# A change to a kernel

A Trainium2 kernel in raw Bass. Each change is traced through the code before it is run; then its result is given, and at the end why.

## The inputs

From the reference program:

~~~python
kernel_name = 'mk_conv_attn_hybrid_d2_conv_nchw2048_r4_cdaf0f'
~~~

The reference program's inputs, by name, type and shape:

~~~text
x: float32 [8, 512, 16, 16]
L0_conv_cfc_w: float32 [512, 3]
L0_conv_bn_w: float32 [512]
L0_conv_bn_b: float32 [512]
L1_attn_w_q: float32 [512, 512]
L1_attn_w_k: float32 [512, 512]
L1_attn_w_v: float32 [512, 512]
L1_attn_w_o: float32 [512, 512]
L1_ffn_gate_w: float32 [8, 512]
L1_ffn_wg: float32 [8, 512, 256]
L1_ffn_wu: float32 [8, 512, 256]
L1_ffn_wd: float32 [8, 256, 512]
L1_ffn_sg: float32 [512, 512]
L1_ffn_su: float32 [512, 512]
L1_ffn_sd: float32 [512, 512]
~~~

## The kernel

This version passes the check below. Parts that the changes do not touch are left out, as marked.

~~~python
from contextlib import ExitStack
import numpy as np
import concourse.bass as bass
from concourse import mybir
B, C, S = 8, 512, 256
NH, D = 16, 32
E, I = 8, 256
IS = 512
P = 128
CB = C // P
TT = S // P
NT = B * TT
# ... lines 13 to 20 left out
NTILES = (2 * B * S + E * (P - 1)) // P
# ... lines 22 to 25 left out
fp32r = mybir.dt.float32r
fp16 = mybir.dt.float16
i32 = mybir.dt.int32
u32 = mybir.dt.uint32
# ... lines 30 to 51 stand in the diff
        self.base = 0
    def up(self):
        self.n += 1
        return self.value()
    def value(self):
        return self.n + self.base
    def enter(self, turn, per):
        self.start, self.per = self.n, per
        self.base = turn * per
    def leave(self, turns):
        assert self.n - self.start == self.per, (self.n - self.start, self.per)
        self.n += (turns - 1) * self.per
        self.base = 0
def layer_kernel(nc, x, params, wqkvo, gate, ws, wgu, wd, out):
    ctx = ExitStack()
    with ctx:
        def sb(name, shape, dt=fp32, scope=ctx):
            return scope.enter_context(nc.sbuf_tensor(name, shape, dt))
        x2_rows = nc.dram_tensor("x2_rows", [B * S, C], fp32, kind="Internal").ap()
        x2_cols = nc.dram_tensor("x2_cols", [B * P, CB * S], fp32, kind="Internal").ap()
# ... lines 72 to 74 left out
        ones = sb("ones", [P, P])
        before = sb("before", [P, P])
        iota_f = sb("iota_f", [P, P])
        token_f = sb("token_f", [P, 2 * NT])
        maxes = sb("maxes", [P, NT, 8])
        topi = sb("topi", [P, NT, 8])
        w12 = sb("w12", [P, 2, NT])
        slots = sb("slots", [P, 2 * NT], u32)
        ids = sb("ids", [P, NTILES], u32)
        tile_expert = sb("tile_expert", [1, NTILES], u32)
        a_scope = ExitStack()
        sw_h = sb("sw_h", [P, 3, CB * C], fp32r, a_scope)
        sw_l = sb("sw_l", [P, 3, CB * C], fp32r, a_scope)
# ... lines 88 to 94 stand in the diff
        kT = sb("kT", [P, CB, S], fp32, a_scope)
        v = sb("v", [P, TT, C], fp32, a_scope)
        probs = sb("probs", [P, 4, 2 * 384], fp32, a_scope)
        rden = sb("rden", [P, S], fp32, a_scope)
        att = sb("att", [P, S], fp32, a_scope)
# ... lines 100 to 105 stand in the diff
        idx8 = sb("idx8", [P, TT, 8], u32, a_scope)
        mean_var = sb("mean_var", [P, TT, 2], fp32, a_scope)
        bn6 = sb("bn6", [P, TT, 6], fp32, a_scope)
        var_eps = sb("var_eps", [P, TT], fp32, a_scope)
# ... lines 110 to 137 left out
        es = sb("es", [P, I])
        eh = sb("eh", [P, I])
        ehT = sb("ehT", [P, I])
        yo = sb("yo", [P, 3, C])
# ... lines 142 to 156 stand in the diff
        masked = sb("masked", [P, 2 * NT, E], fp32, b_scope)
        cmp = sb("cmp", [P, E, NT], fp32, b_scope)
        cmp8 = sb("cmp8", [P, 2, E, E], fp32, b_scope)
        s8 = sb("s8", [P, 4, E], fp32, b_scope)
        te = sb("te", [1, NTILES, E], fp32, b_scope)
        te_f = sb("te_f", [1, NTILES], fp32, b_scope)
        ex = sb("ex", [P, 4, NT], fp32, b_scope)
# ... lines 164 to 171 left out
        PS = [scores[:, i, :] for i in range(4)]
        PS += [ctx.enter_context(nc.psum_tensor(f"PS{i}", [P, 512], fp32))[:, :] for i in range(4, 8)]
        score_bank, od_bank, ring_bank = PS[0:4], PS[4], PS[5:8]
        gu_bank, dn_bank = PS[0:2], PS[2:4]
        route_bank, ids_bank = PS[4], PS[5]
# ... lines 177 to 185 left out
        dve_step, pool_step, act_step = sem("dve_step"), sem("pool_step"), sem("act_step")
# ... lines 187 to 194 left out
        var1_ready, rstd1_ready, var2_ready, rstd2_ready = (
            sem("var1_ready"), sem("rstd1_ready"), sem("var2_ready"), sem("rstd2_ready"))
        xn_ready, xt_h_done, x2_ready = sem("xn_ready"), sem("xt_h_done"), sem("x2_ready")
        ring_full = [sem(f"ring_full{k}") for k in range(RING)]
        ring_free = [sem(f"ring_free{k}") for k in range(RING)]
        scores_full, tanh_done, exp_done, mask_done = (
# ... lines 201 to 203 left out
        x2_stored, x2T_stored = sem("x2_stored"), sem("x2T_stored")
        attention_over = sem("attention_over")
        wgu_loaded, wd_loaded = sem("wgu_loaded"), sem("wd_loaded")
        xc_loaded, xb_h_done, xb_l_done = sem("xc_loaded"), sem("xb_h_done"), sem("xb_l_done")
        gu_full, silu_done, h_done, hh_done, hl_done = (
            sem("gu_full"), sem("silu_done"), sem("h_done"), sem("hh_done"), sem("hl_done"))
        dn_full, dn_free = sem("dn_full"), sem("dn_free")
        chosen_ready, prefix_full, gap_exp = (
            sem("chosen_ready"), sem("prefix_full"), sem("gap_exp"))
        onehot_ready, ids_full, ids_ready, experts_ready = (
            sem("onehot_ready"), sem("ids_full"), sem("ids_ready"), sem("experts_ready"))
# ... lines 215 to 225 left out
        def stand_alone(eng):
            eng.sem_inc(wait_carrier, 1)
        def tile_at(b, tt):
            return at(T, b)[:, tt * C:(tt + 1) * C]
        def filled(part, item, s):
            k, used = ring(part, item, s)
            return ring_full[k], used + 1
        def emptied(part, item, s):
            k, used = ring(part, item, s)
            return ring_free[k], used + 1
# ... lines 236 to 243 left out
        def _(sp):
# ... lines 245 to 247 left out
            for k in range(NW):
                if k >= 3:
                    sp.wait_ge(wlo_done, k - 2)
                sp.dma_start(stage[:, k % 3, :], chunk_of(k, wqkvo, ws)).then_inc(stage_loaded[k % 3], 16)
            def store_x2(b):
                sp.wait_ge(x2_ready, b + 1)
                sp.dma_start(x2_rows[bass.ds(b * S, S), :].rearrange("(t p) c -> p t c", p=P),
                             x2[:, :].rearrange("p (t c) -> p t c", t=TT)).then_inc(x2_stored, 16)
            def store_x2T(part, b, s):
                sp.wait_ge(*emptied(part, "X2T0", s))
# ... lines 258 to 273 stand in the diff
                sp.wait_ge(xb_l_done, b)
                sp.dma_start(xc[:, :], x2_cols[bass.ds(b * P, P), :]).then_inc(xc_loaded, 16)
                sp.dma_start(at(wgu_sb, b), at(wgu, b)).then_inc(wgu_loaded, 16)
            sp.wait_ge(dn_full, B)
            for e in range(E):
                sp.dma_start(at(wd_sb, e), at(wd, e)).then_inc(wd_loaded, 16)
            with sp.Fori(0, NTILES // 3) as i:
                for k in range(3):
                    sp.wait_ge(yo_ready, 3 * i + k + 1)
                    sp.dma_start(y_slots[bass.ds((3 * i + k) * P, P), :], yo[:, k, :]).then_inc(yo_stored[k], 16)
            with sp.Fori(0, NT // 4) as i:
                for k in range(4):
                    sp.wait_ge(fin_ready, 4 * i + k + 1)
                    sp.dma_start(out[bass.ds((4 * i + k) * P, P), :], fin[:, k, 1, :]).then_inc(out_stored[k], 16)
            for k in range(4):
                sp.wait_ge(out_stored[k], 16 * (NT // 4))
        @block.gpsimd
        def _(pool):
# ... lines 292 to 297 left out
            ):
                pool.affine_select(out=t, in_=t, compare_op=op, fill=fill, base=base, pattern=pattern,
                                   channel_multiplier=mult).then_inc(consts_done, 1)
# ... lines 301 to 310 left out
            for k in range(NW):
                pool.wait_ge(whi_done, k + 1)
                pool.tensor_tensor(chunk_of(k, w_l, sw_l), stage[:, k % 3, :],
                                   chunk_of(k, w_h, sw_h).bitcast(fp32), ALU.subtract).then_inc(wlo_done, 1)
# ... lines 315 to 317 left out
            def rstd_of(var_ready, rstd_ready, b):
                pool.wait_ge(var_ready, b + 1)
                pool.tensor_tensor(rstd[:, :], var_eps[:, :], powers[:, 0:TT], ALU.pow).then_inc(rstd_ready, 1)
# ... lines 321 to 325 left out
                    ins = pool.affine_select(out=t, in_=t, compare_op=ALU.is_ge, fill=0.0, base=0,
                                             pattern=[[0, 2], [1, P]], channel_multiplier=-1)
                ins.then_inc(mask_done, 1)
            def att_low(b, c):
# ... lines 330 to 338 stand in the diff
                mask(b, 5)
                mask(b, 6)
                att_low(b, 1)
# ... lines 342 to 352 stand in the diff
                    pool.wait_ge(hh_done, CB * b + j + 1)
                    pool.tensor_tensor(hl[:, j, :], hf[:, j % 2, :], hh[:, j, :].bitcast(fp32),
                                       ALU.subtract).then_inc(hl_done, 1)
            with pool.Fori(0, B) as b:
                hidden_low_of(b)
            pool.wait_ge(ids_ready, 1)
            for t in range(NTILES):
                if t >= 3:
                    pool.wait_ge(xT_full, t - 2)
                pool.indirect_dma_start(xg[:, t % 3, :], None, x2_rows[:, :],
                                        bass.IndirectOffsetOnAxis(ids[:, t:t + 1], 0)).then_inc(xg_loaded[t % 3], 16)
            for k in range(3):
                pool.wait_ge(yo_stored[k], 16 * (NTILES // 3))
# ... lines 366 to 373 left out
        def _(act):
            act.dma_start(prm[:, :], params).then_inc(prm_loaded, 16)
            act.dma_start(gate_sb[:, :, :], gate).then_inc(gate_loaded, 16)
            for k in range(NW):
                act.wait_ge(stage_loaded[k % 3], 16 * (k // 3 + 1))
                act.activation(chunk_of(k, w_h, sw_h), stage[:, k % 3, :], ACT.Copy).then_inc(whi_done, 1)
            act.wait_ge(z_ready, 1)
            act.activation(small[:, 15, :], small[:, 14, :], ACT.Exp, scale=-1.0).then_inc(ez_ready, 1)
            def tokens(part, b, s):
                for tt in range(TT):
                    act.wait_ge(*filled(part, f"YT{tt}", s))
                    k, _ = ring(part, f"YT{tt}", s)
                    act.activation(tile_at(b, tt), ring_bank[k], ACT.Copy).then_inc(ring_free[k], 1)
            def xt_high(part, s):
                for h in range(2):
                    act.wait_ge(*filled(part, f"XN{h}", s))
                    k, _ = ring(part, f"XN{h}", s)
                    act.activation(xt_h[:, 2 * h:2 * h + 2, :].rearrange("p c s -> p (c s)"), ring_bank[k],
                                   ACT.Copy).then_inc(xt_h_done, 1)
            def values(part, s):
                for tt in range(TT):
                    act.wait_ge(*filled(part, f"V{tt}", s))
                    k, _ = ring(part, f"V{tt}", s)
                    act.activation(v[:, tt, :], ring_bank[k], ACT.Copy).then_inc(ring_free[k], 1)
            def soft(b, p, first=False):
                act.wait_ge(scores_full, 8 * b + p + 1)
                if not (first and p < 4):
                    act.wait_ge(pv_done, 4 * b + p // 2 - 1)
                act.activation(probs[:, p % 4, :].rearrange("p (h q) -> p h q", h=2),
                               scores[:, 2 * (p % 2):2 * (p % 2) + 2, 0:384], ACT.Tanh,
                               scale=1.0 / (np.sqrt(D) * SOFTCAP)).then_inc(tanh_done, 1)
                act.wait_ge(tanh_done, 8 * b + p + 1)
                act.activation(probs[:, p % 4, :], probs[:, p % 4, :], ACT.Exp, scale=SOFTCAP).then_inc(exp_done, 1)
            def att_high(b, c):
                act.wait_ge(att_ready, 4 * b + c + 1)
                act.activation(att_h[:, c, :], att[:, :], ACT.Copy).then_inc(att_h_done, 1)
            def x2_transposed(part, s):
                for h in range(2):
# ... lines 412 to 465 stand in the diff
            def gated(t):
                act.wait_ge(egu_full, t + 1)
                act.activation(es[:, :], egu_bank[:, 0:I], ACT.Silu).then_inc(esilu_done, 1)
            act.wait_ge(dn_full, B)
# ... lines 470 to 475 left out
        def _(dve):
            n = Steps()
            def fill(t, value):
                dve.memset(t, value).then_inc(fills_done, 1)
# ... lines 480 to 500 left out
            def step_of(ins):
                ins.then_inc(dve_step, 1)
                return n.up()
# ... lines 504 to 606 left out
            def affine(b):
                xb = at(T, b).rearrange("p (k s) -> p k s", k=CB)
                ab, bb = coefA[:, bass.ds(b * CB, CB)], coefB[:, bass.ds(b * CB, CB)]
                for k in range(CB):
                    ins = dve.tensor_scalar(front[:, k * S:(k + 1) * S], xb[:, k, :], ab[:, k:k + 1], bb[:, k:k + 1],
                                            ALU.mult, ALU.add)
                ins.then_inc(y_ready, 1)
# ... lines 614 to 628 left out
            def first_norm(part, b, s):
                for tt in range(TT):
                    dve.wait_ge(*emptied(part, f"YT{tt}", s))
                layernorm(front, b, var1_ready, rstd1_ready).then_inc(xn_ready, 1)
            def xt_low(part, b, s):
                for h in range(2):
                    dve.wait_ge(xt_h_done, 2 * b + h + 1)
                    k, _ = ring(part, f"XN{h}", s)
                    dve.tensor_tensor(xt_l[:, 2 * h:2 * h + 2, :].rearrange("p c s -> p (c s)"), ring_bank[k],
                                      xt_h[:, 2 * h:2 * h + 2, :].rearrange("p c s -> p (c s)").bitcast(fp32),
                                      ALU.subtract).then_inc(ring_free[k], 1)
            def project_out(part, item, s):
                dve.wait_ge(*filled(part, item, s))
                k, _ = ring(part, item, s)
                h = int(item[1])
                dst = (qT if item[0] == "Q" else kT)[:, 2 * h:2 * h + 2, :].rearrange("p c s -> p (c s)")
                dve.tensor_copy(dst, ring_bank[k]).then_inc(ring_free[k], 1)
            def normalise(b, c, first=False):
                dve.wait_ge(pv_done, 4 * b + c + 1)
                dve.wait_ge(dve_step, step_of(dve.reciprocal(rden[:, :], od_bank[:, S:2 * S])))
                if not first:
                    dve.wait_ge(att_l_done, 4 * b + c)
                dve.tensor_tensor(att[:, :], od_bank[:, 0:S], rden[:, :], ALU.mult).then_inc(att_ready, 1)
            def gate_top(part, b, s):
                dve.wait_ge(*filled(part, "GT", s))
                k, _ = ring(part, "GT", s)
                dve.tensor_copy(lg[:, :], ring_bank[k][:, 0:TT * E]).then_inc(ring_free[k], 1)
                dve.wait_ge(*emptied(part, "GT", s))
# ... lines 657 to 659 left out
                dve.wait_ge(dve_step, n.value())
# ... lines 661 to 663 left out
                dve.wait_ge(dve_step, n.value())
                step_of(dve.tensor_copy(maxes[:, bass.ds(b * TT, TT), :], top8[:, :, :]))
                dve.wait_ge(dve_step, step_of(dve.tensor_copy(topi[:, bass.ds(b * TT, TT), :], idx8[:, :, :])))
            def second(part, b, s, first=False):
                for tt in range(TT):
                    dve.wait_ge(*filled(part, f"OP{tt}", s))
                    k, _ = ring(part, f"OP{tt}", s)
                    dve.tensor_tensor(tile_at(b, tt), ring_bank[k], tile_at(b, tt),
                                      ALU.add).then_inc(ring_free[k], 1)
                for tt in range(TT):
                    dve.wait_ge(*emptied(part, f"OP{tt}", s))
# ... lines 675 to 732 stand in the diff
                for k, d in enumerate((1, 2, 4, 8)):
                    dst = R[k % 2]
                    step_of(dve.tensor_copy(dst[:, 0:d, :], src[:, 0:d, :]))
# ... lines 736 to 742 stand in the diff
                dve.wait_ge(dve_step, step_of(dve.tensor_tensor(
                    cmp[:, :, :], s8[:, 0, :].unsqueeze(2).to_broadcast([P, E, NT]),
                    iota_f[:, 0:NT].unsqueeze(1).to_broadcast([P, E, NT]), ALU.is_gt)))
                step_of(dve.tensor_reduce(s8[:, 1, :], cmp[:, :, :], AX.X, ALU.add))
                dve.wait_ge(dve_step, step_of(dve.tensor_tensor(
                    cmp8[:, 0, :, :], iota_f[:, 0:E].unsqueeze(1).to_broadcast([P, E, E]),
                    iota_f[:, 0:E].unsqueeze(2).to_broadcast([P, E, E]), ALU.is_lt)))
                dve.wait_ge(dve_step, step_of(dve.tensor_tensor(
# ... lines 751 to 756 stand in the diff
                    step_of(dve.tensor_tensor(masked[:, j * NT:(j + 1) * NT, :], picked[:, j, :, :], R[0], ALU.mult))
                dve.wait_ge(dve_step, n.value())
                dve.wait_ge(dve_step, step_of(dve.tensor_reduce(slot_f[:, 0, :], masked[:, :, :], AX.X, ALU.add)))
                step_of(dve.tensor_copy(slots[:, :], slot_f[:, 0, :]))
                dve.wait_ge(dve_step, step_of(dve.tensor_copy(slot_i[:, 0, :], slot_f[:, 0, :])))
                step_of(dve.tensor_scalar(slot_i[:, 1, :], slot_i[:, 0, :], 7, None, ALU.logical_shift_right))
# ... lines 763 to 801 stand in the diff
            def hidden_T(t):
                dve.wait_ge(hT_full, t + 1)
                dve.tensor_copy(ehT[:, :], hT_bank[:, 0:I]).then_inc(hT_ready, 1)
# ... lines 805 to 817 left out
            dve.wait_ge(dn_free, B)
# ... lines 819 to 838 left out
        def _(pe):
# ... lines 840 to 869 left out
            def y_transposes(part, b, s):
                pe.wait_ge(y_ready, b + 1)
                for tt in range(TT):
                    bank, full = begin(part, f"YT{tt}", s)
                    for k in range(CB):
                        ins = pe.transpose(bank[:, k * P:(k + 1) * P], front[:, k * S + tt * P:k * S + (tt + 1) * P],
                                           ident[:, :])
                    ins.then_inc(full, 1)
            def transposes(part, name, src, s):
                for h in range(2):
                    bank, full = begin(part, f"{name}{h}", s)
                    for k in range(2):
                        for tt in range(TT):
                            at_c = tt * C + (2 * h + k) * P
                            ins = pe.transpose(bank[:, k * S + tt * P:k * S + (tt + 1) * P], src[:, at_c:at_c + P],
                                               ident[:, :])
                    ins.then_inc(full, 1)
            def wslice(t, j, k, lo_, hi_):
                return t[:, j, k * C + lo_:k * C + hi_]
            def heads_projection(part, item, s):
                j = "QK".index(item[0])
                bank, full = begin(part, item, s)
                for m in range(2):
                    lo_ = (2 * int(item[1]) + m) * P
                    ins = triple(bank[:, m * S:(m + 1) * S], range(CB),
                                 lambda k, a: wslice((w_h, w_l)[a], j, k, lo_, lo_ + P),
                                 lambda k, a: (xt_h, xt_l)[a][:, k, :])
                ins.then_inc(full, 1)
            def values_projection(part, s, tt):
                bank, full = begin(part, f"V{tt}", s)
                triple(bank, range(CB), lambda k, a: (xt_h, xt_l)[a][:, k, tt * P:(tt + 1) * P],
                       lambda k, a: wslice((w_h, w_l)[a], 2, k, 0, C)).then_inc(full, 1)
            def head_scores(b, p, first):
                if not (first and p < 2):
                    pe.wait_ge(tanh_done, 8 * b + p - 1)
                for h in (2 * p, 2 * p + 1):
                    bank, c, r = score_bank[2 * (p % 2) + h % 2], h // HC, D * (h % HC)
                    pe.matmul(bank[:, 0:S], kT[r:r + D, c, 0:P], qT[r:r + D, c, :], start=True, stop=True)
                    ins = pe.matmul(bank[:, S:S + P], kT[r:r + D, c, P:S], qT[r:r + D, c, P:S], start=True, stop=True)
                ins.then_inc(scores_full, 1)
            def head_values(b, c, first):
# ... lines 911 to 922 left out
            def out_projection(part, b):
                pe.wait_ge(att_l_done, 4 * b + 4)
                for tt in range(TT):
# ... lines 926 to 934 stand in the diff
                for tt in range(TT):
                    for k in range(CB):
                        ins = pe.matmul(bank[:, tt * E:(tt + 1) * E], x2T[:, k * S + tt * P:k * S + (tt + 1) * P],
                                        gate_sb[:, k, :], start=k == 0, stop=k == CB - 1)
                ins.then_inc(full, 1)
# ... lines 940 to 1001 stand in the diff
                bank = gu_bank[j % 2]
                for g in range(2):
                    ins = triple(bank[:, g * S:(g + 1) * S], range(CB),
                                 lambda k, a: wslice((sw_h, sw_l)[a], g, k, j * P, (j + 1) * P),
                                 lambda k, a: (xb_h, xb_l)[a][:, k, :])
                ins.then_inc(gu_full, 1)
            def down_chunk(b, j, first):
                pe.wait_ge(hl_done, CB * b + j + 1)
                if j == 0 and not first:
                    pe.wait_ge(dn_free, b)
                for tt in range(TT):
                    for m, (a, c) in enumerate(((0, 0), (0, 1), (1, 0))):
                        ins = pe.matmul(dn_bank[tt], (hh, hl)[a][:, j, tt * P:(tt + 1) * P],
                                        wslice((sw_h, sw_l)[c], 2, j, 0, C), start=j == 0 and m == 0,
# ... lines 1016 to 1037 stand in the diff
                    ins = pe.transpose(xT_bank[:, c * P:(c + 1) * P], xg[:, k, c * P:(c + 1) * P], ident[:, :])
                ins.then_inc(xT_full, 1)
            def expert_hidden(t, e):
                pe.wait_ge(xT_ready, t + 1)
# ... lines 1042 to 1087 left out
def kernel(**inputs):
# ... lines 1089 to 1108 left out
    ins, args = {}, []
# ... lines 1110 to 1116 left out
    tokens = r.results[0]["out_tokens"]
    return np.ascontiguousarray(tokens.reshape(B, S, C).transpose(0, 2, 1)).reshape(B, C, 16, 16)
~~~

## The check

Each version is built for the chip and then run in the instruction-level simulator with its race detector on. The run must end, and the outputs must be finite and agree with the reference within bounds. A version can fail by a data race, a semaphore race, a deadlock, NaN or inf, wrong values, a read of memory that it has not written, or a refusal by the build. The simulator fills memory that was never written with NaN and refuses most reads of bytes that still belong to an earlier tile.

## Change 1, to the kernel above

~~~diff
--- before.py
+++ after.py
@@ -30,22 +30,26 @@
 ALU = mybir.AluOpType
 ACT = mybir.ActivationFunctionType
 AX = mybir.AxisListType
-FRONT_ONLY = ["YT0", "YT1", "XN0", "XN1", "Q0", "K0", "Q1", "K1", "V0", "V1"]
-STEP_FIRST = ["YT0", "YT1", "XN0", "XN1", "Q0", "K0", "Q1", "K1", "V0", "V1", "OP0", "OP1"]
-STEP_MID = ["YT0", "YT1", "X2T0", "X2T1", "GT", "XN0", "XN1", "Q0", "K0", "Q1", "K1", "V0", "V1", "OP0", "OP1"]
-STEP_LAST = ["X2T0", "X2T1", "GT", "OP0", "OP1"]
-TAIL = ["X2T0", "X2T1", "GT"]
 RING = 3
+STEP = ["XN0", "XN1", "X2T0", "X2T1", "GT", "Q0", "K0", "Q1", "K1", "V0", "V1", "YT0", "YT1", "OP0", "OP1"]
+GATE_ITEMS = ["X2T0", "X2T1", "GT"]
+PARTS = {
+    "lead": (1, ["YT0", "YT1"]),
+    "front": (1, [i for i in STEP[:13] if i not in GATE_ITEMS]),
+    "first": (1, [i for i in STEP if i not in GATE_ITEMS]),
+    "mid": (B - 3, STEP),
+    "late": (1, [i for i in STEP if i[:2] != "YT"]),
+    "last": (1, GATE_ITEMS + ["OP0", "OP1"]),
+    "tail": (1, GATE_ITEMS),
+}
 def ring(part, item, b):
-    order, first, per = {
-        "front": (FRONT_ONLY, 0, 0),
-        "first": (STEP_FIRST, len(FRONT_ONLY), 0),
-        "mid": (STEP_MID, len(FRONT_ONLY) + len(STEP_FIRST), len(STEP_MID) // RING),
-        "last": (STEP_LAST, len(FRONT_ONLY) + len(STEP_FIRST) + (B - 2) * len(STEP_MID), 0),
-        "tail": (TAIL, len(FRONT_ONLY) + len(STEP_FIRST) + (B - 2) * len(STEP_MID) + len(STEP_LAST), 0),
-    }[part]
-    n = first + order.index(item)
-    return n % RING, n // RING + ((b - 1) * per if per else 0)
+    n = 0
+    for name, (steps, items) in PARTS.items():
+        if name == part:
+            break
+        n += steps * len(items)
+    n += items.index(item)
+    return n % RING, n // RING + ((b - 1) * (len(items) // RING) if part == "mid" else 0)
 class Steps:
     def __init__(self):
         self.n = 0
@@ -88,7 +92,6 @@
         w_h = sb("w_h", [P, 4, CB * C], fp32r, a_scope)
         w_l = sb("w_l", [P, 4, CB * C], fp32r, a_scope)
         front = sb("front", [P, CB * S], fp32, a_scope)
-        x2 = sb("x2", [P, TT * C], fp32, a_scope)
         xt_h = sb("xt_h", [P, CB, S], fp32r, a_scope)
         xt_l = sb("xt_l", [P, CB, S], fp32r, a_scope)
         qT = sb("qT", [P, CB, S], fp32, a_scope)
@@ -100,6 +103,7 @@
         att_h = sb("att_h", [P, CB, S], fp32r, a_scope)
         att_l = sb("att_l", [P, CB, S], fp32r, a_scope)
         x2T = sb("x2T", [P, CB * S], fp32, a_scope)
+        x2 = sb("x2", [P, TT * C], fp32, a_scope)
         gate_sb = sb("gate_sb", [P, CB, E], fp32, a_scope)
         lg = sb("lg", [P, TT * E], fp32, a_scope)
         top8 = sb("top8", [P, TT, 8], fp32, a_scope)
@@ -142,15 +146,15 @@
         sw_words = 2 * 3 * CB * C
         sb("gap", [P, sw_words - (E * (I // P) * C + C + 3 * I + 3 * C)])
         wgu_sb = sb("wgu_sb", [P, E, CB * 2 * I])
-        xg = sb("xg", [P, 3, C])
         b_scope = ExitStack()
         xc = sb("xc", [P, CB * S], fp32, b_scope)
         xb_h = sb("xb_h", [P, CB, S], fp32r, b_scope)
         xb_l = sb("xb_l", [P, CB, S], fp32r, b_scope)
+        hh = sb("hh", [P, CB, S], fp32r, b_scope)
+        hl = sb("hl", [P, CB, S], fp32r, b_scope)
         sg = sb("sg", [P, 2, S], fp32, b_scope)
         hf = sb("hf", [P, 2, S], fp32, b_scope)
-        hh = sb("hh", [P, CB, S], fp32r, b_scope)
-        hl = sb("hl", [P, CB, S], fp32r, b_scope)
+        xg = sb("xg", [P, 3, C], fp32, b_scope)
         picked = sb("picked", [P, 2, NT, E], fp32, b_scope)
         chosen = sb("chosen", [P, NT, E], fp32, b_scope)
         r4 = sb("r4", [P, 4, NT, E], fp32, b_scope)
@@ -258,16 +262,19 @@
                 sp.wait_ge(*emptied(part, "X2T1", s))
                 sp.dma_start(x2_cols[bass.ds(b * P, P), :], x2T[:, :]).then_inc(x2T_stored, 16)
             store_x2(0)
-            with sp.Fori(1, B - 1) as b:
+            with sp.Fori(1, B - 2) as b:
                 store_x2T("mid", b - 1, b)
                 store_x2(b)
+            store_x2T("late", B - 3, B - 2)
+            store_x2(B - 2)
+            sp.wait_ge(*filled("late", "XN1", B - 2))
+            sp.wait_ge(x2T_stored, 16)
+            sp.dma_start(xc[:, :], x2_cols[0:P, :]).then_inc(xc_loaded, 16)
             store_x2T("last", B - 2, B - 1)
             store_x2(B - 1)
             store_x2T("tail", B - 1, B)
-            sp.wait_ge(attention_over, 1)
+            sp.wait_ge(gu_full, 1)
             sp.wait_ge(x2T_stored, 16 * B)
-            sp.wait_ge(x2_stored, 16 * B)
-            sp.dma_start(xc[:, :], x2_cols[0:P, :]).then_inc(xc_loaded, 16)
             sp.dma_start(at(wgu_sb, 0), at(wgu, 0)).then_inc(wgu_loaded, 16)
             with sp.Fori(1, B) as b:
                 sp.wait_ge(xc_loaded, 16 * b)
@@ -330,9 +337,7 @@
                 pool.wait_ge(att_h_done, 4 * b + c + 1)
                 pool.tensor_tensor(att_l[:, c, :], att[:, :], att_h[:, c, :].bitcast(fp32),
                                    ALU.subtract).then_inc(att_l_done, 1)
-            def step(b, has_front):
-                if has_front:
-                    rstd_of(var1_ready, rstd1_ready, b + 1)
+            def step(b, has_next):
                 for p in range(5):
                     mask(b, p)
                 att_low(b, 0)
@@ -342,11 +347,15 @@
                 mask(b, 7)
                 att_low(b, 2)
                 att_low(b, 3)
+                if has_next:
+                    rstd_of(var1_ready, rstd1_ready, b + 2)
                 rstd_of(var2_ready, rstd2_ready, b)
             rstd_of(var1_ready, rstd1_ready, 0)
+            rstd_of(var1_ready, rstd1_ready, 1)
             step(0, True)
-            with pool.Fori(1, B - 1) as b:
+            with pool.Fori(1, B - 2) as b:
                 step(b, True)
+            step(B - 2, False)
             step(B - 1, False)
             def hidden_low_of(b):
                 for j in range(CB):
@@ -412,54 +421,63 @@
                     act.wait_ge(*filled(part, f"X2T{h}", s))
                     k, _ = ring(part, f"X2T{h}", s)
                     act.activation(x2T[:, 512 * h:512 * (h + 1)], ring_bank[k], ACT.Copy).then_inc(ring_free[k], 1)
-            def step(part, b, has_front, has_back):
+            def step(part, b, has_front, has_back, has_next):
                 first = isinstance(b, int) and b == 0
                 soft(b, 0, first)
+                soft(b, 1, first)
                 if has_front:
-                    tokens(part, b + 1, b)
-                soft(b, 1, first)
+                    xt_high(part, b)
+                soft(b, 2, first)
+                soft(b, 3, first)
                 if has_back:
                     x2_transposed(part, b)
-                soft(b, 2, first)
-                soft(b, 3, first)
-                if has_front:
-                    xt_high(part, b)
                 soft(b, 4, first)
                 att_high(b, 0)
                 soft(b, 5, first)
+                att_high(b, 1)
                 soft(b, 6, first)
-                att_high(b, 1)
                 soft(b, 7, first)
                 att_high(b, 2)
                 att_high(b, 3)
                 if has_front:
                     values(part, b)
+                if has_next:
+                    tokens(part, b + 2, b)
                 if has_back:
                     act.wait_ge(x2T_stored, 16 * b)
-            tokens("front", 0, 0)
+            def split_high(b):
+                act.wait_ge(xc_loaded, 16 * (b + 1))
+                act.activation(xb_h[:, :, :].rearrange("p c s -> p (c s)"), xc[:, :], ACT.Copy).then_inc(xb_h_done, 1)
+            tokens("lead", 0, 0)
             xt_high("front", 0)
             values("front", 0)
+            tokens("front", 1, 0)
             act.wait_ge(wlo_done, NW)
-            step("first", 0, True, False)
-            with act.Fori(1, B - 1) as b:
-                step("mid", b, True, True)
-            step("last", B - 1, False, True)
+            step("first", 0, True, False, True)
+            with act.Fori(1, B - 2) as b:
+                step("mid", b, True, True, True)
+            step("late", B - 2, True, True, False)
+            split_high(0)
+            step("last", B - 1, False, True, False)
+            def gated_shared(b, j):
+                act.wait_ge(gu_full, CB * b + j + 1)
+                act.activation(sg[:, j % 2, :], gu_bank[j % 2][:, 0:S], ACT.Silu).then_inc(silu_done, 1)
+                act.wait_ge(h_done, CB * b + j + 1)
+                act.activation(hh[:, j, :], hf[:, j % 2, :], ACT.Copy).then_inc(hh_done, 1)
+            gated_shared(0, 0)
+            gated_shared(0, 1)
             x2_transposed("tail", B)
+            gated_shared(0, 2)
+            gated_shared(0, 3)
+            split_high(1)
             act.wait_ge(attention_over, 1)
             act.activation(ex[:, 1, :], ex[:, 0, :], ACT.Exp).then_inc(gap_exp, 1)
-            def shared(b, first=False):
-                act.wait_ge(xc_loaded, 16 * (b + 1))
-                if not first:
-                    act.wait_ge(gu_full, CB * b)
-                act.activation(xb_h[:, :, :].rearrange("p c s -> p (c s)"), xc[:, :], ACT.Copy).then_inc(xb_h_done, 1)
+            with act.Fori(1, B - 1) as b:
                 for j in range(CB):
-                    act.wait_ge(gu_full, CB * b + j + 1)
-                    act.activation(sg[:, j % 2, :], gu_bank[j % 2][:, 0:S], ACT.Silu).then_inc(silu_done, 1)
-                    act.wait_ge(h_done, CB * b + j + 1)
-                    act.activation(hh[:, j, :], hf[:, j % 2, :], ACT.Copy).then_inc(hh_done, 1)
-            shared(0, True)
-            with act.Fori(1, B) as b:
-                shared(b)
+                    gated_shared(b, j)
+                split_high(b + 1)
+            for j in range(CB):
+                gated_shared(B - 1, j)
             def x_transposed(t):
                 act.wait_ge(xT_full, t + 1)
                 act.activation(xgT[:, :], xT_bank, ACT.Copy).then_inc(xT_ready, 1)
@@ -675,58 +693,85 @@
                 if not first:
                     dve.wait_ge(x2_stored, 16 * b)
                 layernorm(x2, b, var2_ready, rstd2_ready).then_inc(x2_ready, 1)
-            def step(part, b, has_front, has_back):
+            def split_low(b):
+                dve.wait_ge(xb_h_done, b + 1)
+                dve.tensor_tensor(xb_l[:, :, :].rearrange("p c s -> p (c s)"), xc[:, :],
+                                  xb_h[:, :, :].rearrange("p c s -> p (c s)").bitcast(fp32),
+                                  ALU.subtract).then_inc(xb_l_done, 1)
+            def step(part, b, has_front, has_back, has_next):
                 first = isinstance(b, int) and b == 0
                 if has_front:
-                    affine(b + 1)
-                    first_norm(part, b + 1, b)
+                    xt_low(part, b + 1, b)
+                normalise(b, 0, first)
                 if has_back:
                     gate_top(part, b - 1, b)
                 if has_front:
-                    xt_low(part, b + 1, b)
-                normalise(b, 0, first)
-                if has_front:
                     project_out(part, "Q0", b)
-                    project_out(part, "K0", b)
                 normalise(b, 1)
                 if has_front:
+                    project_out(part, "K0", b)
                     project_out(part, "Q1", b)
+                if has_next:
+                    affine(b + 2)
+                normalise(b, 2)
+                if has_front:
                     project_out(part, "K1", b)
-                normalise(b, 2)
                 normalise(b, 3)
+                if has_next:
+                    first_norm(part, b + 2, b)
+                if not (has_front or has_next):
+                    split_low(0)
                 second(part, b, b, first)
             affine(0)
-            first_norm("front", 0, 0)
+            first_norm("lead", 0, 0)
             xt_low("front", 0, 0)
+            affine(1)
             for item in ("Q0", "K0", "Q1", "K1"):
                 project_out("front", item, 0)
-            step("first", 0, True, False)
-            with dve.Fori(1, B - 1) as b:
+            first_norm("front", 1, 0)
+            step("first", 0, True, False, True)
+            with dve.Fori(1, B - 2) as b:
                 n.enter(b - 1, 18)
-                step("mid", b, True, True)
-                n.leave(B - 2)
-            step("last", B - 1, False, True)
+                step("mid", b, True, True, True)
+                n.leave(B - 3)
+            step("late", B - 2, True, True, False)
+            step("last", B - 1, False, True, False)
+            def hidden_shared(b, j, first=False):
+                dve.wait_ge(silu_done, CB * b + j + 1)
+                if not (first and j < 2):
+                    dve.wait_ge(hl_done, CB * b + j - 1)
+                dve.tensor_tensor(hf[:, j % 2, :], gu_bank[j % 2][:, S:2 * S], sg[:, j % 2, :],
+                                  ALU.mult).then_inc(h_done, 1)
+            def add_shared(b):
+                dve.wait_ge(dn_full, b + 1)
+                for tt in range(TT):
+                    ins = dve.tensor_tensor(tile_at(b, tt), dn_bank[tt], tile_at(b, tt), ALU.add)
+                ins.then_inc(dn_free, 1)
+            hidden_shared(0, 0, True)
+            hidden_shared(0, 1, True)
             gate_top("tail", B - 1, B)
+            hidden_shared(0, 2)
+            hidden_shared(0, 3)
             dve.wait_ge(x2_stored, 16 * B)
             dve.wait_ge(x2T_stored, 16 * B)
             dve.tensor_tensor(ex[:, 0, :], maxes[:, :, 1], maxes[:, :, 0], ALU.subtract).then_inc(attention_over, 1)
-            def first_part():
-                for j in range(2):
-                    step_of(dve.tensor_tensor(
-                        picked[:, j, :, :], iota_f[:, 0:E].unsqueeze(1).to_broadcast([P, NT, E]),
-                        topi[:, :, j:j + 1].to_broadcast([P, NT, E]), ALU.is_equal))
-                dve.wait_ge(dve_step, n.value())
-                dve.tensor_tensor(chosen[:, :, :], picked[:, 0, :, :], picked[:, 1, :, :],
-                                  ALU.add).then_inc(chosen_ready, 1)
-                dve.wait_ge(gap_exp, 1)
-                dve.wait_ge(dve_step, step_of(dve.tensor_scalar(ex[:, 2, :], ex[:, 1, :], 1.0, None, ALU.add)))
-                dve.wait_ge(dve_step, step_of(dve.reciprocal(w12[:, 0, :], ex[:, 2, :])))
-                step_of(dve.tensor_tensor(w12[:, 1, :], w12[:, 0, :], ex[:, 1, :], ALU.mult))
-            def second_part():
-                R = [r4[:, k, :, :] for k in range(4)]
-                prefix = route_bank[:, 0:P].rearrange("p (t e) -> p t e", e=E)
+            for j in range(2):
+                step_of(dve.tensor_tensor(
+                    picked[:, j, :, :], iota_f[:, 0:E].unsqueeze(1).to_broadcast([P, NT, E]),
+                    topi[:, :, j:j + 1].to_broadcast([P, NT, E]), ALU.is_equal))
+            dve.wait_ge(dve_step, n.value())
+            dve.tensor_tensor(chosen[:, :, :], picked[:, 0, :, :], picked[:, 1, :, :],
+                              ALU.add).then_inc(chosen_ready, 1)
+            split_low(1)
+            dve.wait_ge(gap_exp, 1)
+            dve.wait_ge(dve_step, step_of(dve.tensor_scalar(ex[:, 2, :], ex[:, 1, :], 1.0, None, ALU.add)))
+            dve.wait_ge(dve_step, step_of(dve.reciprocal(w12[:, 0, :], ex[:, 2, :])))
+            step_of(dve.tensor_tensor(w12[:, 1, :], w12[:, 0, :], ex[:, 1, :], ALU.mult))
+            R = [r4[:, k, :, :] for k in range(4)]
+            prefix = route_bank[:, 0:P].rearrange("p (t e) -> p t e", e=E)
+            total, running = R[3], R[1]
+            def running_sums():
                 dve.wait_ge(prefix_full, 1)
-                total = R[3]
                 step_of(dve.tensor_copy(total, route_bank[:, P:2 * P].rearrange("p (t e) -> p t e", e=E)))
                 dve.wait_ge(dve_step, n.value())
                 src = total
@@ -736,7 +781,7 @@
                     step_of(dve.tensor_tensor(dst[:, d:NT, :], src[:, d:NT, :], src[:, 0:NT - d, :], ALU.add))
                     dve.wait_ge(dve_step, n.value())
                     src = dst
-                running = src
+            def expert_starts():
                 dve.wait_ge(dve_step, step_of(dve.tensor_tensor(R[0], running, total, ALU.subtract)))
                 dve.wait_ge(dve_step, step_of(dve.tensor_tensor(R[2], prefix, R[0], ALU.add)))
                 dve.wait_ge(dve_step, step_of(dve.tensor_scalar(s8[:, 0, :], running[:, NT - 1, :], 1.0 / P, None, ALU.mult)))
@@ -751,6 +796,7 @@
                     cmp8[:, 1, :, :], cmp8[:, 0, :, :], s8[:, 1, :].unsqueeze(1).to_broadcast([P, E, E]), ALU.mult)))
                 dve.wait_ge(dve_step, step_of(dve.tensor_reduce(s8[:, 2, :], cmp8[:, 1, :, :], AX.X, ALU.add)))
                 dve.wait_ge(dve_step, step_of(dve.tensor_scalar(s8[:, 3, :], s8[:, 2, :], float(P), None, ALU.mult)))
+            def pair_slots():
                 dve.wait_ge(dve_step, step_of(dve.tensor_tensor(
                     R[0], R[2], s8[:, 3, :].unsqueeze(1).to_broadcast([P, NT, E]), ALU.add)))
                 for j in range(2):
@@ -763,39 +809,49 @@
                 dve.wait_ge(dve_step, step_of(dve.tensor_scalar(slot_i[:, 2, :], slot_i[:, 0, :], P - 1, None,
                                                                 ALU.bitwise_and)))
                 dve.wait_ge(dve_step, step_of(dve.tensor_copy(slot_f[:, 1:3, :], slot_i[:, 1:3, :])))
+            def tile_experts():
                 dve.wait_ge(dve_step, step_of(dve.tensor_tensor(
                     te[:, :, :], iota_f[0:1, 0:NTILES].unsqueeze(2).to_broadcast([1, NTILES, E]),
                     s8[0:1, 2, :].unsqueeze(1).to_broadcast([1, NTILES, E]), ALU.is_ge)))
                 dve.wait_ge(dve_step, step_of(dve.tensor_reduce(te_f[:, :], te[:, :, :], AX.X, ALU.add)))
                 dve.tensor_scalar(tile_expert[:, :], te_f[:, :], -1.0, None, ALU.add).then_inc(experts_ready, 1)
-                for c in range(2 * NT):
+            def one_hots(part):
+                for c in range(part * NT // 4, (part + 1) * NT // 4):
                     dve.tensor_scalar(oh_lo[:, c, :], iota_f[:, :], slot_f[:, 2, c:c + 1], None, ALU.is_equal)
                     ins = dve.tensor_scalar(oh_hi[:, c, 0:NTILES], iota_f[:, 0:NTILES], slot_f[:, 1, c:c + 1],
                                             token_f[:, c:c + 1], ALU.is_equal, ALU.mult)
                 ins.then_inc(onehot_ready, 1)
-            def shared(b, first=False):
-                dve.wait_ge(xb_h_done, b + 1)
-                dve.tensor_tensor(xb_l[:, :, :].rearrange("p c s -> p (c s)"), xc[:, :],
-                                  xb_h[:, :, :].rearrange("p c s -> p (c s)").bitcast(fp32),
-                                  ALU.subtract).then_inc(xb_l_done, 1)
+            hidden_shared(1, 0)
+            add_shared(0)
+            running_sums()
+            hidden_shared(1, 1)
+            expert_starts()
+            hidden_shared(1, 2)
+            pair_slots()
+            hidden_shared(1, 3)
+            split_low(2)
+            tile_experts()
+            for b in (2, 3):
                 for j in range(CB):
-                    dve.wait_ge(silu_done, CB * b + j + 1)
-                    if not (first and j < 2):
-                        dve.wait_ge(hl_done, CB * b + j - 1)
-                    dve.tensor_tensor(hf[:, j % 2, :], gu_bank[j % 2][:, S:2 * S], sg[:, j % 2, :],
-                                      ALU.mult).then_inc(h_done, 1)
-                dve.wait_ge(dn_full, b + 1)
-                for tt in range(TT):
-                    ins = dve.tensor_tensor(tile_at(b, tt), dn_bank[tt], tile_at(b, tt), ALU.add)
-                ins.then_inc(dn_free, 1)
-            first_part()
-            shared(0, True)
-            second_part()
-            shared(1)
-            dve.wait_ge(ids_full, 1)
-            dve.tensor_copy(ids[:, :], ids_bank[:, 0:NTILES]).then_inc(ids_ready, 1)
-            with dve.Fori(2, B) as b:
-                shared(b)
+                    hidden_shared(b, j)
+                    if j == 0:
+                        add_shared(b - 1)
+                    if j == CB - 1:
+                        split_low(b + 1)
+                    one_hots(CB * (b - 2) + j)
+            with dve.Fori(4, B - 1) as b:
+                for j in range(CB):
+                    hidden_shared(b, j)
+                    if j == 0:
+                        add_shared(b - 1)
+                split_low(b + 1)
+            for j in range(CB):
+                hidden_shared(B - 1, j)
+                if j == 0:
+                    add_shared(B - 2)
+                    dve.wait_ge(ids_full, 1)
+                    dve.tensor_copy(ids[:, :], ids_bank[:, 0:NTILES]).then_inc(ids_ready, 1)
+            add_shared(B - 1)
             def hidden(t):
                 dve.wait_ge(esilu_done, t + 1)
                 dve.tensor_tensor(eh[:, :], egu_bank[:, I:2 * I], es[:, :], ALU.mult).then_inc(eh_ready, 1)
@@ -926,9 +982,10 @@
                     bank, full = begin(part, f"OP{tt}", b)
                     triple(bank, range(CB), lambda k, a: (att_h, att_l)[a][:, k, tt * P:(tt + 1) * P],
                            lambda k, a: wslice((w_h, w_l)[a], 3, k, 0, C)).then_inc(full, 1)
-            def gate_logits(part, b, s):
+            def gate_transposes(part, b, s):
                 pe.wait_ge(x2_ready, b + 1)
                 transposes(part, "X2T", x2, s)
+            def gate_logits(part, s):
                 bank, full = begin(part, "GT", s)
                 pe.wait_ge(*emptied(part, "X2T0", s))
                 pe.wait_ge(*emptied(part, "X2T1", s))
@@ -940,62 +997,62 @@
             def front_transposes(part, b, s):
                 pe.wait_ge(xn_ready, b + 1)
                 transposes(part, "XN", front, s)
+            def front_split(part, s):
                 pe.wait_ge(*emptied(part, "XN0", s))
                 pe.wait_ge(*emptied(part, "XN1", s))
-            def step(part, b, has_front, has_back):
+            def step(part, b, has_front, has_back, has_next):
                 first = isinstance(b, int) and b == 0
                 head_scores(b, 0, first)
                 head_scores(b, 1, first)
                 if has_front:
-                    y_transposes(part, b + 1, b)
-                if has_back:
-                    gate_logits(part, b - 1, b)
+                    front_transposes(part, b + 1, b)
                 head_scores(b, 2, first)
                 head_scores(b, 3, first)
+                head_values(b, 0, first)
+                if has_back:
+                    gate_transposes(part, b - 1, b)
+                head_scores(b, 4, first)
+                if has_back:
+                    gate_logits(part, b)
                 if has_front:
-                    pe.wait_ge(xn_ready, b + 2)
-                    transposes(part, "XN", front, b)
-                head_values(b, 0, first)
-                head_scores(b, 4, first)
-                if has_front:
-                    pe.wait_ge(*emptied(part, "XN0", b))
-                    pe.wait_ge(*emptied(part, "XN1", b))
+                    front_split(part, b)
                     heads_projection(part, "Q0", b)
                 head_scores(b, 5, first)
+                head_values(b, 1, first)
                 if has_front:
                     heads_projection(part, "K0", b)
-                head_values(b, 1, first)
                 head_scores(b, 6, first)
-                head_scores(b, 7, first)
                 if has_front:
                     heads_projection(part, "Q1", b)
+                head_scores(b, 7, first)
+                head_values(b, 2, first)
+                if has_front:
                     heads_projection(part, "K1", b)
-                head_values(b, 2, first)
                 head_values(b, 3, first)
                 if has_front:
                     values_projection(part, b, 0)
                     values_projection(part, b, 1)
+                if has_next:
+                    y_transposes(part, b + 2, b)
                 out_projection(part, b)
-            y_transposes("front", 0, 0)
+            y_transposes("lead", 0, 0)
             front_transposes("front", 0, 0)
+            front_split("front", 0)
             pe.wait_ge(wlo_done, NW)
             for item in ("Q0", "K0", "Q1", "K1"):
                 heads_projection("front", item, 0)
             values_projection("front", 0, 0)
             values_projection("front", 0, 1)
+            y_transposes("front", 1, 0)
             for item in ("Q1", "K1", "V0", "V1", "Q0", "K0"):
                 pe.wait_ge(*emptied("front", item, 0))
             pe.wait_ge(gate_loaded, 16)
-            step("first", 0, True, False)
-            with pe.Fori(1, B - 1) as b:
-                step("mid", b, True, True)
-            step("last", B - 1, False, True)
-            gate_logits("tail", B - 1, B)
-            pe.wait_ge(*emptied("tail", "GT", B))
-            pe.wait_ge(chosen_ready, 1)
-            rhs = chosen[:, :, :].rearrange("p t e -> p (t e)")
-            pe.matmul(route_bank[:, 0:P], before[:, :], rhs, start=True, stop=True)
-            pe.matmul(route_bank[:, P:2 * P], ones[:, :], rhs, start=True, stop=True).then_inc(prefix_full, 1)
+            step("first", 0, True, False, True)
+            with pe.Fori(1, B - 2) as b:
+                step("mid", b, True, True, True)
+            step("late", B - 2, True, True, False)
+            pe.wait_ge(*emptied("late", "V1", B - 2))
+            step("last", B - 1, False, True, False)
             def hidden_chunk(b, j, first):
                 if not (first and j < 2):
                     pe.wait_ge(h_done, CB * b + j - 1)
@@ -1016,22 +1073,39 @@
                                         stop=j == CB - 1 and m == 2)
                 if j == CB - 1:
                     ins.then_inc(dn_full, 1)
-            def shared(b, first=False):
+            def shared(b):
                 pe.wait_ge(xb_l_done, b + 1)
-                hidden_chunk(b, 0, first)
+                hidden_chunk(b, 0, False)
+                down_chunk(b - 1, CB - 1, False)
                 for j in range(1, CB):
-                    hidden_chunk(b, j, first)
-                    down_chunk(b, j - 1, first)
-                down_chunk(b, CB - 1, first)
-            shared(0, True)
-            shared(1)
-            pe.wait_ge(onehot_ready, 1)
+                    hidden_chunk(b, j, False)
+                    down_chunk(b, j - 1, False)
+            pe.wait_ge(xb_l_done, 1)
+            pe.wait_ge(tanh_done, 8 * B)
+            hidden_chunk(0, 0, True)
+            hidden_chunk(0, 1, True)
+            down_chunk(0, 0, True)
+            gate_transposes("tail", B - 1, B)
+            hidden_chunk(0, 2, True)
+            gate_logits("tail", B)
+            down_chunk(0, 1, True)
+            hidden_chunk(0, 3, True)
+            down_chunk(0, 2, True)
+            pe.wait_ge(*emptied("tail", "GT", B))
+            pe.wait_ge(chosen_ready, 1)
+            rhs = chosen[:, :, :].rearrange("p t e -> p (t e)")
+            pe.matmul(route_bank[:, 0:P], before[:, :], rhs, start=True, stop=True)
+            pe.matmul(route_bank[:, P:2 * P], ones[:, :], rhs, start=True, stop=True).then_inc(prefix_full, 1)
+            with pe.Fori(1, 4) as b:
+                shared(b)
+            pe.wait_ge(onehot_ready, 2 * CB)
             for c in range(2 * NT):
                 ins = pe.matmul(ids_bank[:, 0:NTILES], oh_lo[:, c, :], oh_hi[:, c, 0:NTILES], start=c == 0,
                                 stop=c == 2 * NT - 1)
             ins.then_inc(ids_full, 1)
-            with pe.Fori(2, B) as b:
+            with pe.Fori(4, B) as b:
                 shared(b)
+            down_chunk(B - 1, CB - 1, False)
             def gather_T(t, k, turn):
                 pe.wait_ge(xg_loaded[k], 16 * (turn + 1))
                 for c in range(CB):
~~~

### Trace

1. The hunks, in order.
- `PARTS`/`ring`: new order of ring items for `ring_full`, `ring_free` and three banks.
- SBUF: `x2` moves behind `x2T`; `xg` moves into `b_scope`; `hh`, `hl` move before `sg`, `hf`.
- SP: loops to `B - 2`, a "late" step, an early `xc` load, the `wgu_sb` load behind `gu_full`.
- Pool: `rstd_of(var1...)` for `b + 2` at the end of a step.
- ACT: `xt_high` moves early, `tokens` late; `split_high`, `gated_shared`.
- DVE: `affine(b + 2)`, `first_norm` late, `project_out` reordered; `split_low`, `hidden_shared`, `add_shared`, routing in pieces, `one_hots`.
- PE: new step order, the tail mixed with shared-expert chunks, `onehot_ready` up to `2 * CB`.

2. Ring arithmetic. The sizes are lead 2, front 10, first 12, mid 15 × 5, late 13, last 5, tail 3. The parts start at 0, 2, 12, 24, 99, 112, 117. Mid starts at 24, so bank 0, and adds 15 // 3 = 5 uses a trip; trip b = 1 has XN0 at bank 0, use 8, and b = 5 at use 28. Late starts at 99: bank 0, use 33. The counts continue. PE in mid begins XN0, XN1, X2T0, X2T1, GT, Q0, K0, Q1, K1, V0, V1, YT0, YT1, OP0, OP1, which is `STEP`. The ring order holds.

3. Does a consumer order deadlock the ring? In mid, Q1 (index 7, bank 1) needs GT (index 4) emptied; `gate_top` stands on DVE before Q0 is drained. K1 (index 8, bank 2) needs Q0, drained before `normalise(b, 1)`. YT1 (index 12, bank 0) needs V0, drained by ACT `values` before `tokens`. `normalise(b, 2)` waits for `att_l_done` 4b + 2, which Pool gives after `mask(b, 6)`; that needs `head_scores(b, 6)`, ahead of Q1 on PE. No cycle appears.

4. DVE step count: the same calls with steps stay in the mid body (four `normalise`, `gate_top`, two layernorms), so 18 holds; `n.leave(B - 3)` is five turns for `Fori(1, 6)`. Consistent.

5. Is `front` overwritten too early? `affine(b + 2)` on DVE follows `xt_low`, which waits for `xt_h_done`; ACT raises that after `filled` XN0 and XN1, so the PE reads of `front` have completed. `y_transposes` waits for `y_ready` b + 3, and `first_norm` waits until both YT banks are emptied. Closed.

6. `qT` and `kT` are single buffers `[P, CB, S]`, holding head scores' operands of batch b while `project_out` writes those of b + 1. The writer is `dst = (qT if item[0] == "Q" else kT)[:, 2 * h:2 * h + 2, :]`, guarded only by `dve.wait_ge(*filled(part, item, s))`. The reader is `pe.matmul(bank[:, 0:S], kT[r:r + D, c, 0:P], qT[r:r + D, c, :], ...)`, with `c = h // HC`. With D = 32, four heads fill 128 partitions, and 16 heads fill CB = 4 blocks, so HC must be 4 for all c to be in range. Pairs p = 0..3 read c = 0, 1; p = 4, 5 read c = 2; p = 6, 7 read c = 3.

7. Q0 and K0 write c = 0, 1. Their projections follow `head_scores(b, 4)` and `head_scores(b, 5)` on PE, so the readers p = 0..3 precede them. The Trainium skill's TensorE page states that matmuls start and complete in program order, so `ring_full` for Q0 or K0 implies that those reads are over. Closed.

8. Q1 writes `qT[:, 2:4, :]`, that is c = 2, 3. The new PE order is:
`head_scores(b, 6, first)`
`heads_projection(part, "Q1", b)`
`head_scores(b, 7, first)`.
The removed order had `head_scores(b, 7, first)` before Q1. Now `ring_full` for Q1 rises before pair 7 is issued. Pair 7 has heads 14 and 15, c = 3, and reads `qT[64:128, 3, :]`, inside the range DVE writes.

9. Is there another edge between them? The DVE side runs `normalise(b, 1)` (waits `pv_done` 4b + 2), K0, Q1. `pv_done` 4b + 2 comes from `head_values(b, 1)`, earlier on PE than pair 6. The PE side of pair 7 waits only for `tanh_done` 8b + 6, from ACT's `soft(b, 5)`. That soft needs `scores_full` 8b + 6 and an earlier `pv_done`; it depends on no Q1 drain and does not hold DVE. For b = 0: DVE may drain Q1 of "first" as soon as its `ring_full` count is met, while PE goes on to `head_scores(0, 7)`. A wait of DVE on `scores_full` 8 or on `tanh_done` 8 before the Q1 copy is not printed anywhere. Nor does PE wait for the Q1 drain before pair 7. The accesses are unordered both ways: if the copy lands first, pair 7 of batch 0 multiplies batch 1's queries.

10. K1 by contrast follows `head_scores(b, 7)` and `head_values(b, 2)` on PE, so its write of `kT[:, 2:4, :]` is ordered. The Q1 slip recurs in "first", all five mid trips and "late"; the front part has no scores in flight.

11. Remaining places. Early `xc` lies over `front`: after `w_h` and `w_l` (64 KiB, matching `wgu_sb`), `xc` is 4 KiB as `front` is; SP waits for late XN1 filled, and late has no `affine` or `first_norm`. `xb_h` over `xt_h`: `split_high(0)` follows ACT's late V1 drain, so the projections are done. `hh`, `hl` over `qT`, `kT` and `sg`, `hf` over `v` are written only after `gu_full`, behind all attention work on PE. The `wgu_sb` load waits for `gu_full` 1, behind the last `out_projection`. PE waits for `tanh_done` 8B before reusing the score banks.

12. Tail shared chunks: `hidden_chunk(0, 2)` waits for `h_done` 1, given after `hidden_shared(0, 0)`; `down_chunk(0, 0)` waits for `hl_done` 1. DVE takes `hidden_shared(0, 0)`, `(0, 1)`, then `gate_top`, whose GT matmuls PE issues after `hidden_chunk(0, 2)`; no cycle. `one_hots` raises `onehot_ready` eight times, parts 0..7 of four columns each, covering 2 * NT = 32 columns and matching `2 * CB`. PE's wait stands after `shared(3)`, which needs nothing later from DVE.

13. Weighing: the build shows no new illegal operand, and the ring and the tail close. The one open place is the DVE write of `qT[:, 2:4, :]` for Q1 against the PE read in `head_scores(b, 7)`, met already in the step for b = 0 and unordered on every schedule. Wrong values would be its consequence if the detector did not report it first. The forecast is a data race.

Verdict before the run: it fails with a data race (chance of passing: 4 in 100).

### Result

The version failed with a data race.

~~~text
RaceCondition: Single-core race (core 0)
WRITE(qT) without proper synchronization with prior op READ(qT) which is PE instruction #310, but this WRITE is only synchronized with PE instructions through #309.
Prior Instruction I-2701 :  PE Matmult wait:S[tanh_done]>=6 out=[dt.float32@scores_set+1024:[[2048, 128], [1, 256]]] in=[dt.float32@qT_set+66304:[[1024, 32], [1, 256]], dt.float32@kT_set+66304:[[1024, 32], [1, 128]]] start_tensor_calc=True stop_tensor_calc=True tile_size=(32, 128) tile_position=(64, 0) 
[cut]
~~~

## Trying a fix

Steps 6, 8 and 9 found it. The read, PE #310, waits `tanh_done` >= 6 and sits at tile_position (64, 0): `head_scores(0, 7)`, head 14. The `qT` write is ordered only through PE #309. Q1's projection must follow pair 7. The message is cut before the writing instruction.

~~~diff
--- before.py
+++ after.py
@@ -1023,7 +1023,7 @@
                     heads_projection(part, "K0", b)
                 head_scores(b, 6, first)
+                head_scores(b, 7, first)
                 if has_front:
                     heads_projection(part, "Q1", b)
-                head_scores(b, 7, first)
                 head_values(b, 2, first)
                 if has_front:
~~~

PE now issues pair 7 before the Q1 projection, so `ring_full` for Q1 covers every read of `qT[:, 2:4, :]` in first, mid and late. Ring order and all counts stay. Pair 7 needs only `tanh_done` 8b + 6, which `soft(b, 5)` gives without a Q1 drain, so no cycle arises. K1 is still later. The remaining risk is a fault in the reworked tail or the overlaid buffers that this race hid. Chance of passing: 85 in 100.

The patched version passed the check.

The pass confirms that issuing `head_scores(b, 7, first)` before the Q1 projection closes the race, with ring order and counts intact; the patched version was not run on a chip. It cures the fault and gives up Q1's place between pairs 6 and 7.

"Q1's projection must follow pair 7" is too strong: a DVE wait for `scores_full` 8b + 8 before the Q1 copy would likely order it too (not run).

## Why change 1 failed

The deciding rule, from code and message, is that a semaphore covers only instructions up to its increment. Before the change, pair 7 was issued ahead of Q1's projection, so `ring_full` for Q1 covered its reads.

A chip is exposed too: the skill's architecture page calls unsynced concurrent access to the same memory a real hazard, and pair 7 could read batch 1's queries (not run).

The trace in hindsight. The forecast of a data race was right, for the true cause. Steps 8 and 9 decided it.

The numbers recount correctly: part starts 0, 2, 12, 24, 99, 112, 117, and eight `one_hots` parts of four columns for 32.

Step 9's `pv_done` order and step 4's count of 18 rest partly on left-out lines. Step 10's claim for "mid" and "late" is not shown by the message, which names batch 0 only, but the same lines serve those parts. The patched version's pass supports the ring and tail steps in the simulator only.

To carry over. When a matmul is moved among matmuls that still read the buffer which the drain of its result overwrites, check that every reader of the old data in that slice is issued before the matmul carrying the semaphore increment that the drain waits for, or that another wait orders the drain after those readers.
